# A change to a kernel

A Trainium2 kernel in raw Bass. Each change is traced through the code before it is run; then its result is given, and at the end why.

## The inputs

From the reference program:

~~~python
kernel_name = 'mk_gnn_preln_d1_gnn_r64_00b106'
_drawn_inputs = setup_inputs
def setup_inputs(seed: int=0):
    np.random.seed(seed)
    _w = jnp.asarray
    def _rec_inputs():
        import jax
        import jax.numpy as jnp
        _gk = jax.random.key(seed)
        x = -0.0003713 + 1 * jax.random.normal(jax.random.fold_in(_gk, 1), (100000, 128), jnp.float32)
        src = jax.random.randint(jax.random.fold_in(_gk, 2), (25000,), 0, 100000, jnp.int32)
        dst = jnp.minimum((100000 * jax.random.uniform(jax.random.fold_in(_gk, 3), (25000,)) ** 2.0).astype(jnp.int32), 99999)
        _o = jnp.argsort(dst, stable=True)
        src = src[_o]
        dst = dst[_o]
        return (x, src, dst)
    x, src, dst = _rec_inputs()
    def _L0_gnn_setup():
        import jax, jax.numpy as jnp
        import numpy as np
        N = 100000
        E = 15625
        D_IN = 128
        D_OUT = 128
        key = jax.random.key(seed)
        ks = jax.random.split(key, 6)
        ego_embedding = jax.random.normal(ks[0], (N, D_IN), dtype=jnp.float32)
        norm = jax.random.uniform(ks[1], (N, 1), dtype=jnp.float32)
        src = jax.random.randint(ks[2], (E,), 0, N, dtype=jnp.int32)
        dst = jax.random.randint(ks[3], (E,), 0, N, dtype=jnp.int32)
        s = 1.0 / np.sqrt(D_IN)
        W1 = jax.random.uniform(ks[4], (D_IN, D_OUT), dtype=jnp.float32, minval=-s, maxval=s)
        W2 = jax.random.uniform(ks[5], (D_IN, D_OUT), dtype=jnp.float32, minval=-s, maxval=s)
        return {'ego_embedding': ego_embedding, 'norm': norm, 'src': src, 'dst': dst, 'W1': W1, 'W2': W2}
    _L0_gnn_all = _L0_gnn_setup()
    _L0_gnn_in = {k: v for k, v in _L0_gnn_all.items() if k in ('W1', 'W2')}
    del _L0_gnn_all
    return {'x': x, 'src': src, 'dst': dst, 'L0_gnn_W1': _L0_gnn_in['W1'], 'L0_gnn_W2': _L0_gnn_in['W2']}
def setup_inputs(seed=0):
    import zlib
    import numpy as np
    out = dict(_drawn_inputs(seed))
    spreads = {}
    factors = {'L0_gnn_W2': 3.703}
    for name, (base, spread) in spreads.items():
        noise = np.random.default_rng([zlib.crc32(name.encode()), seed]).standard_normal(out[name].shape)
        drawn = base * np.exp(spread * noise) if base else spread * noise
        out[name] = jnp.asarray(drawn.astype(out[name].dtype))
    for name, factor in factors.items():
        out[name] = (out[name] * factor).astype(out[name].dtype)
    return out
~~~

## The kernel

This version passes the check below. Parts that the changes do not touch are left out, as marked.

~~~python
from contextlib import ExitStack
import numpy as np
import concourse.bass as bass
from concourse import mybir
ALU = mybir.AluOpType
ACT = mybir.ActivationFunctionType
AX = mybir.AxisListType
F32 = mybir.dt.float32
F16 = mybir.dt.float16
BF16 = mybir.dt.bfloat16
I32 = mybir.dt.int32
P = 128
D = 128
EPS = 1e-5
NORM_MIN = 1e-12
SLOPE = 0.2
TD = 16
TE = 4
TS = TD + 2 * TE
NQ = TD // 4
BUFS = 4
XBUFS = 12
UN = 12
class Step:
    def __init__(self, blk, r):
        self.blk, self.r = blk, r
    def __call__(self, d=0):
        return self.blk * UN + (self.r + d)
    def buf(self, d=0, n=BUFS):
        return (self.r + d) % n
    def dma(self, d=0, per=1, n=BUFS):
        return (self.blk * (UN // n) + ((self.r + d) // n + 1)) * (16 * per)
def gnn_preln_kernel(nc, x, src, dst, W1, W2, out):
    N = x.shape[0]
    E = src.shape[0]
    CH = P * TD
    STEPS = -(-N // CH)
    G = STEPS * TE
    assert G * P >= E and D == x.shape[1]
    LASTP = (N - (STEPS - 1) * CH) // TD
    assert (STEPS - 1) * CH + LASTP * TD == N
    Q = G // 2
    QW = 2 * P
    QF = E // QW
    QR = E - QF * QW
    assert QF == Q - 1 and 0 < QR < QW
    RW = G
    RL = E - (P - 1) * RW
    assert 0 < RL <= RW and 2 * RW + TE <= 512
    BEYOND = 1 << 17
    assert N < BEYOND
    PAD = float(1 << 20)
    AHEAD = 5
    LOOPS = (STEPS - 1 - AHEAD) // UN
    srcd = nc.dram_tensor("src_rows", [Q, QW], F32).ap()
    nfd = nc.dram_tensor("same_segment", [Q, QW], BF16).ap()
    GP = G * P
    CW = 4 * P
    padded = nc.dram_tensor("padded_edges", [2, GP], I32).ap()
    sdst = nc.dram_tensor("sorted_dst", [GP + 2, 1], I32).ap()
    ssrc = nc.dram_tensor("sorted_src", [GP + 2, 1], I32).ap()
    flagd = nc.dram_tensor("late_flag", [1, 1], I32).ap()
    lated = nc.dram_tensor("edge_rows", [Q * P, 2 * D], F32).ap()
    with ExitStack() as ctx:
        def sb(name, shape, dt=F32):
            return ctx.enter_context(nc.sbuf_tensor(name, shape, dt))
        def sem(name):
            return ctx.enter_context(nc.semaphore(name))
        def sems(name, n=BUFS):
            return [sem(f"{name}{i}") for i in range(n)]
        ident = sb("ident", [P, P])
        nident = sb("nident", [P, P])
        w1 = sb("w1", [P, D])
        w2 = sb("w2", [P, D])
        eps = sb("eps", [P, 1])
        ones = sb("ones", [1, 1])
        xin = sb("xin", [P, BUFS, TD * D])
        ybuf = sb("ybuf", [P, BUFS, TD * D])
        xo = sb("xo", [P, 2, TD * D])
        ct = sb("ct", [P, 2, 4 * D])
        xs = sb("xs", [P, XBUFS, TE, D])
        xd = sb("xd", [P, XBUFS, TE, D])
        srow = sb("srow", [P, BUFS, TE * P])
        ge = sb("ge", [P, 2, 2, TE * P], F16)
# ... lines 85 to 89 left out
        cnt = sb("cnt", [P, TE])
        deg = sb("deg", [P, TE])
        same = sb("same", [P, BUFS, TE * P], BF16)
        hs = sb("hs", [P, 2, TE, D])
        hd = sb("hd", [P, 2, TE, D])
        hdt = sb("hdt", [P, 2, TE * P])
        agg = sb("agg", [P, 2, TE * P])
        prod = sb("prod", [P, 2, TE * P])
        msg = sb("msg", [P, 2, TE * D])
        ye = sb("ye", [P, BUFS, TE * D])
        oe = sb("oe", [P, BUFS, TE, D])
        bst = sb("bst", [P, 2, TS * 3])
        mean = bst[:, :, 1::3]
        m2 = bst[:, :, 2::3]
        guard = sb("guard", [P, BUFS, TD + TE])
        sd = sb("sd", [P, 2 * TE])
        rs = sb("rs", [P, 2, 2 * TE])
        scs = sb("scs", [P, 2, 2 * TE])
        bia = sb("bia", [P, 2, 2 * TE])
        ss = sb("ss", [P, BUFS, TD + TE])
        d2 = sb("d2", [P, TD + 3 * TE])
        dd = sb("dd", [P, TD + 3 * TE])
        rd = sb("rd", [P, TD + 3 * TE])
        junk = sb("junk", [P, TD + TE, D], BF16)
        cjk = sb("cjk", [P, TE, RW], BF16)
        idx = sb("idx", [P, STEPS, 3, 2, 2], I32)
        idl = sb("idl", [P, Q, 2], I32)
        nd = sb("nd", [P, Q, 2])
# ... lines 118 to 148 left out
        pt = ctx.enter_context(nc.psum_tensor("pt", [P, 2, 512], F32))
        pu = ctx.enter_context(nc.psum_tensor("pu", [P, 2, 512], F32))
        pe_s = ctx.enter_context(nc.psum_tensor("pe_s", [P, 512], F32))
        pe_d = ctx.enter_context(nc.psum_tensor("pe_d", [P, 512], F32))
        pe_m = ctx.enter_context(nc.psum_tensor("pe_m", [P, 512], F32))
        pe_x = ctx.enter_context(nc.psum_tensor("pe_x", [P, 512], F32))
        turned = [pt[:, 0, :], pt[:, 1, :], pu[:, 0, :], pu[:, 1, :], pe_s[:], pe_d[:], pe_m[:], pe_x[:]]
        s_filled = sem("s_filled")
        s_nat = sem("s_nat")
        s_w = sem("s_w")
        s_zero = sem("s_zero")
        s_ident = sem("s_ident")
        s_iota = sem("s_iota")
        s_const = sem("s_const")
        s_ch = sem("s_ch")
        s_endc = sem("s_endc")
        s_carryrow = sem("s_carryrow")
        s_late = sem("s_late")
        s_ends = sem("s_ends")
        s_carry = sem("s_carry")
        s_firstc = sem("s_firstc")
        s_firsts = sem("s_firsts")
        s_totalrow = sem("s_totalrow")
        s_totals = sem("s_totals")
        s_natf = sem("s_natf")
        s_turn = sem("s_turn")
        s_idx = sem("s_idx")
# ... lines 176 to 194 left out
        x_loaded = sems("x_loaded")
        x_loaded2 = sems("x_loaded2_")
        same_loaded = sems("same_loaded")
        xs_got = sems("xs_got", XBUFS)
# ... lines 199 to 209 left out
        sstaged = sem("sstaged")
        bn_done = sem("bn_done")
        edge_bn_done = sem("edge_bn_done")
        sd_ready = sem("sd_ready")
        rs_chain = sem("rs_chain")
        affine_ready = sem("affine_ready")
        relu_done = sem("relu_done")
        et_done = sem("et_done")
        hdt_done = sem("hdt_done")
        scan_done = sem("scan_done")
        prod_done = sem("prod_done")
        em_done = sem("em_done")
        msg_done = sem("msg_done")
        ye_done = sem("ye_done")
        t_done = sem("t_done")
        t_evac = sem("t_evac")
        m_done = sem("m_done")
        u_evac = sem("u_evac")
        y_done = sem("y_done")
        ss_done = sem("ss_done")
        d2_ready = sem("d2_ready")
        dd_ready = sem("dd_ready")
        rd_ready = sem("rd_ready")
        f_done = sem("f_done")
        late_got = sems("late_got", 2)
        late_put = sem("late_put")
        lstaged = sem("lstaged")
        def steps(eng, do, last):
            for i in range(UN):
                do(Step(0, i), i)
            with eng.Fori(1, LOOPS) as blk:
                for r in range(UN):
                    do(Step(blk, r), None)
            for i in range(LOOPS * UN, last + 1):
                do(Step(LOOPS, i - LOOPS * UN), i)
        def has(i, d):
            return i is None or 0 <= i + d < STEPS
        def whole(n):
            return [(0, n // 16 * 16), (n // 16 * 16, n)] if n % 16 else [(0, n)]
        def chunk(t, s, i, d):
            if i is not None and i + d == STEPS - 1:
                return t[(STEPS - 1) * CH:N, :].rearrange("(p t) f -> p (t f)", t=TD), whole(LASTP)
            return t[bass.ds(s(d) * CH, CH), :].rearrange("(p t) f -> p (t f)", t=TD), whole(P)
        def more(i, d):
            return 16 * (len(whole(LASTP)) - 1) if i is not None and i + d == STEPS - 1 else 0
        block = ctx.enter_context(nc.Block())
        @block.sync
        def _(sp):
# ... lines 258 to 281 left out
            def load_srow(s, d):
                sp.dma_start(
                    srow[:, s.buf(d), :],
                    src_flat[bass.ds(s(d) * (TE * P), TE * P)].rearrange("(o w) -> o w", o=1).to_broadcast([P, TE * P]),
                ).then_inc(srow_loaded[s.buf(d)], 16)
# ... lines 287 to 290 left out
            def do(s, i):
                if has(i, 0):
                    if has(i, -4):
                        sp.wait_ge(f_done, s(-3))
                    src_rows, parts = chunk(x, s, i, 0)
                    for half, loaded in enumerate((x_loaded, x_loaded2)):
                        f = slice(half * TD * D // 2, (half + 1) * TD * D // 2)
                        for lo, hi in parts:
                            sp.dma_start(xin[lo:hi, s.buf(), f], src_rows[lo:hi, f]).then_inc(loaded[s.buf()], 16)
                    sp.dma_start(
                        same[:, s.buf(), :],
                        same_flat[bass.ds(s() * (TE * P), TE * P)].rearrange("(o w) -> o w", o=1).to_broadcast([P, TE * P]),
                    ).then_inc(same_loaded[s.buf()], 16)
                if has(i, 3):
                    if has(i, -1):
                        sp.wait_ge(ge_done, s())
                    load_srow(s, 3)
                if has(i, -4):
                    sp.wait_ge(f_done, s(-3))
                    dst_rows, parts = chunk(out, s, i, -4)
                    for lo, hi in parts:
                        sp.dma_start(dst_rows[lo:hi], xo[lo:hi, s.buf(-4, 2), :]).then_inc(out_stored[s.buf(-4)], 16)
                    sp.dma_start(lated[bass.ds(s(-4) * (2 * P), 2 * P), :].rearrange("(h p) w -> p h w", h=2),
                                 oe[:, s.buf(-4), :, :].rearrange("p (h t) f -> p h (t f)", h=2)
                                 ).then_inc(late_stored[s.buf(-4)], 16)
            steps(sp, do, STEPS + 3)
            for b in range(BUFS):
                n = len(range(b, STEPS, BUFS))
                sp.wait_ge(out_stored[b], 16 * n + (more(STEPS - 1, 0) if b == (STEPS - 1) % BUFS else 0))
                sp.wait_ge(late_stored[b], 16 * n)
        @block.gpsimd
        def _(pool):
            pool.memset(ident[:], 0.0).then_inc(s_zero, 1)
            pool.iota(iotai, pattern=[[1, QW]], base=0, channel_multiplier=0)
            pool.iota(rowi[:, 0:1], pattern=[[0, 1]], base=0, channel_multiplier=1).then_inc(s_iota, 1)
# ... lines 326 to 330 left out
            with pool.If(unsorted > 0):
# ... lines 332 to 347 left out
                def load_chunk(c):
                    pool.dma_start(crowi, padded[0, bass.ds(c * CW, CW)].rearrange("(o w) -> o w", o=1)
                                   .to_broadcast([P, CW])).then_inc(u_row, 16)
                load_chunk(0)
                with pool.Fori(1, GP // CW) as c:
# ... lines 353 to 356 left out
                def stage_group(g, b):
                    pool.tensor_copy(estage[:, b, :], ecol[:, bass.ds(g, 1), :].rearrange("p o c -> p (o c)")
                                     ).then_inc(u_staged, 1)
                def put_group(g, b, first=False, last=False):
                    if not first:
                        pool.wait_ge(u_put, g * 32)
                    pool.wait_ge(u_staged, g + 1)
                    if not last:
                        stage_group(g + 1, 1 - b)
                    for c, to in ((1, sdst), (2, ssrc)):
                        pool.indirect_dma_start(
                            out=to, out_offset=bass.IndirectOffsetOnAxis(ap=estage[:, b, 0:1], axis=0),
                            in_=estage[:, b, c:c + 1], in_offset=None, bounds_check=end_limit, oob_is_err=False,
                        ).then_inc(u_put, 16)
# ... lines 371 to 386 left out
            row_limit = pool.to_reg(N - 1)
            def gather(to, rows, index, limit, done):
                pool.indirect_dma_start(out=to, out_offset=None, in_=rows,
                                        in_offset=bass.IndirectOffsetOnAxis(ap=index, axis=0),
                                        bounds_check=limit, oob_is_err=False).then_inc(done, 16)
            def scatter(rows, index, done):
                pool.indirect_dma_start(out=out, out_offset=bass.IndirectOffsetOnAxis(ap=index, axis=0),
                                        in_=rows, in_offset=None,
                                        bounds_check=row_limit, oob_is_err=False).then_inc(done, 16)
            def stage_gather(s, d):
                pool.tensor_copy(stage[:, s.buf(d, XBUFS), :],
                                 idx[:, bass.ds(s(d), 1), 0:2, :, :].rearrange("p o a q h -> p (o a q h)")
                                 ).then_inc(staged, 1)
            def stage_scatter(s, d):
                pool.tensor_copy(sstage[:, s.buf(d), :],
                                 idx[:, bass.ds(s(d), 1), 2:3, :, :].rearrange("p o a q h -> p (o a q h)")
                                 ).then_inc(sstaged, 1)
            def gather_rows(s, i, d):
# ... lines 405 to 409 left out
                if has(i, after):
                    used = s.buf(after, XBUFS)
                    pool.wait_ge(xs_got[used], s.dma(after, TE, XBUFS))
                    pool.wait_ge(xd_got[used], s.dma(after, TE, XBUFS))
                pool.wait_ge(staged, s(d + 1))
                if has(i, d + 1):
# ... lines 416 to 424 left out
            def do(s, i):
                if has(i, AHEAD):
                    gather_rows(s, i, AHEAD)
                if has(i, -3):
                    b = s.buf(-3)
                    pool.wait_ge(f_done, s(-2))
                    pool.wait_ge(out_stored[b], s.dma(-3) + more(i, -3))
                    if has(i, -4):
                        pool.wait_ge(out_stored[s.buf(-4)], s.dma(-4))
                    if has(i, -6):
                        pool.wait_ge(scattered[s.buf(-6)], s.dma(-6, TE))
                    pool.wait_ge(sstaged, s(-2))
                    if has(i, -2):
                        stage_scatter(s, -2)
                    for k in range(TE):
                        scatter(oe[:, b, k, :], sstage[:, b, k:k + 1], scattered[b])
            steps(pool, do, STEPS + 2)
            for b in range(BUFS):
                n = len(range(b, STEPS, BUFS))
                pool.wait_ge(scattered[b], 16 * TE * n)
                pool.wait_ge(out_stored[b], 16 * n + (more(STEPS - 1, 0) if b == (STEPS - 1) % BUFS else 0))
                pool.wait_ge(late_stored[b], 16 * n)
            pool.wait_ge(s_flag, 16)
            late = pool.value_load(flagd, min_val=0, max_val=1)
            with pool.If(late > 0):
                def bring(q, b):
                    pool.tensor_copy(lstage[:, b, :], idl[:, bass.ds(q, 1), :].rearrange("p o h -> p (o h)")
                                     ).then_inc(lstaged, 1)
                    pool.dma_start(lrow[:, b, :], lated[bass.ds(q * P, P), :]).then_inc(late_got[b], 16)
                def put(q, b, times, first=False, last=False):
                    pool.wait_ge(late_got[b], times * 16 + 16)
                    if not first:
                        pool.wait_ge(late_put, q * 32)
                    pool.wait_ge(lstaged, q + 1)
                    if not last:
                        bring(q + 1, 1 - b)
                    for h in range(2):
                        scatter(lrow[:, b, h * D:(h + 1) * D], lstage[:, b, h:h + 1], late_put)
                bring(0, 0)
                put(0, 0, 0, first=True)
                with pool.Fori(0, Q // 2 - 1) as half:
                    put(half * 2 + 1, 1, half)
                    put(half * 2 + 2, 0, half + 1)
                put(Q - 1, 1, Q // 2 - 1, last=True)
                pool.wait_ge(late_put, 32 * Q)
            pool.nop()
        @block.vector
        def _(dve):
            link = [0]
            def chain(ins):
                link[0] += 1
                ins.then_inc(s_ch, 1)
                dve.wait_ge(s_ch, link[0])
# ... lines 478 to 481 left out
            dve.memset(nat[:, 3, :], 0).then_inc(s_filled, 1)
            dve.memset(eps[:], EPS)
            dve.memset(ones[:], 1.0)
            dve.memset(rows, 0.0)
            dve.memset(onesq, 1.0)
            dve.memset(guard[:], NORM_MIN * NORM_MIN)
            dve.memset(d2[:], 1.0)
            dve.wait_ge(s_iota, 1)
            dve.tensor_scalar(ioq, iotai[0:Q, :], 1.0, None, ALU.add)
            chain(dve.tensor_scalar(rowi[:, 1:2], rowi[:, 0:1], 1, None, ALU.logical_shift_right))
            dve.tensor_scalar(lim[:], rowi[:, 1:2], float(CH), float(CH - 1), ALU.mult, ALU.add)
            dve.wait_ge(s_ident, 1)
            dve.tensor_scalar(nident[:], ident[:], -1.0, None, ALU.mult).then_inc(s_const, 1)
            dve.wait_ge(s_nat, 16 * (6 + 3 * len(whole(QF))))
            dve.scalar_tensor_tensor(flf, nat[:, 1, :], 0.0, nat[:, 0, :], ALU.add, ALU.is_gt, accum_out=ucol[:]
                                     ).then_inc(s_unsorted, 1)
            def local(chain):
                dve.tensor_copy(natf[:, 0, :], nat[:, 3, :])
                chain(dve.tensor_copy(df, nat[:, 0, :]))
                dve.tensor_scalar(natf[:, 1, :], df, float(N - 1), None, ALU.min)
                chain(dve.tensor_tensor(nf, nat[:, 0, :], nat[:, 1, :], ALU.is_equal))
                dve.tensor_tensor(nl, nat[:, 0, :], nat[:, 2, :], ALU.is_equal)
                dve.tensor_copy(nf16[:], nf)
                chain(dve.tensor_tensor_scan(cloc, nf, onesq, 0.0, ALU.mult, ALU.add))
                dve.tensor_copy(endc[:, 0:1], cloc[:, QW - 1:QW])
                dve.tensor_copy(endc[:, 2:3], nf[:, 0:1])
                dve.scalar_tensor_tensor(endc[:, 1:2], cloc[:, QW - 1:QW], float(QW), nf[:, 0:1],
                                         ALU.is_equal, ALU.mult)
                chain(dve.tensor_tensor(fsm, cloc, ioq, ALU.is_equal))
                chain(dve.tensor_scalar(flf, df, lim[:, 0:1], None, ALU.is_gt))
                chain(dve.tensor_tensor(natf[:, 7, :], flf, nl, ALU.max))
                chain(dve.scalar_tensor_tensor(natf[:, 3, :], natf[:, 7, :], PAD, df, ALU.mult, ALU.add))
                chain(dve.tensor_scalar(natf[:, 7, :], flf, -1.0, 1.0, ALU.mult, ALU.add))
                chain(dve.tensor_tensor(flf, natf[:, 7, :], nl, ALU.max))
                chain(dve.scalar_tensor_tensor(natf[:, 4, :], flf, PAD, df, ALU.mult, ALU.add))
                chain(dve.tensor_scalar(flf, natf[:, 4, :], float(N), None, ALU.is_lt))
                chain(dve.tensor_reduce(endc[:, 4:5], flf, AX.X, ALU.max))
            dve.wait_ge(s_unsorted, 1)
            local(chain)
            dve.wait_ge(s_urow, 1)
            chain(dve.tensor_reduce(umax[:], pe_x[0:1, 0:Q], AX.X, ALU.max))
            dve.tensor_scalar(ufli[:], umax[:], 1.0, None, ALU.min).then_inc(s_uflag, 1)
            dve.wait_ge(s_uflag, 1)
            unsorted = dve.value_load(ufli[:], min_val=0, max_val=1)
            with dve.If(unsorted > 0):
                ulink = [0]
                def uchain(ins, after=0):
                    ulink[0] += 1
                    ins.then_inc(u_ch, 1)
                    dve.wait_ge(u_ch, ulink[0] + after)
# ... lines 532 to 545 left out
                with dve.Fori(0, GP // CW) as c:
# ... lines 547 to 555 left out
                    for k in range(4):
                        dve.wait_ge(u_ch, c * each + (before + 1 + G + k))
                        dve.scalar_tensor_tensor(cjunk, crowf, dcf[:, bass.ds(c * 4 + k, 1)], masks[:, k, :],
                                                 ALU.is_equal, ALU.mult, accum_out=tie[:, k:k + 1]).then_inc(u_ch, 1)
                    dve.wait_ge(u_ch, c * each + (before + 1 + G + 4))
                    dve.tensor_tensor(rank, rank, cacc, ALU.add).then_inc(u_ch, 1)
                    dve.wait_ge(u_ch, c * each + (before + 2 + G + 4))
                    dve.tensor_tensor(rank[:, bass.ds(c * 4, 4)], rank[:, bass.ds(c * 4, 4)], tie, ALU.add
                                      ).then_inc(u_ch, 1)
                dve.wait_ge(u_ch, GP // CW * each + before)
                dve.tensor_scalar(ecol[:, :, 0], rank, 1.0, None, ALU.add).then_inc(u_rank, 1)
                dve.wait_ge(u_rank, 1)
                dve.wait_ge(u_back, 96)
# ... lines 569 to 581 left out
            chain(dve.tensor_tensor_scan(rows[0:1, 3, 0:Q], rows[0:1, 1, 0:Q], rows[0:1, 0, 0:Q], 0.0,
                                         ALU.mult, ALU.add))
            dve.tensor_tensor(rows[0:1, 4, 1:Q], rows[0:1, 2, 1:Q], rows[0:1, 3, 0:Q - 1], ALU.mult).then_inc(s_carryrow, 1)
            dve.wait_ge(s_carry, 1)
            chain(dve.tensor_copy(flr[:], pe_d[0:Q, 0:1]))
# ... lines 587 to 597 left out
            dve.tensor_tensor_scan(rows[0:1, 8, Q - 1::-1], rows[0:1, 7, Q - 1::-1], rows[0:1, 6, Q - 1::-1], 0.0,
                                   ALU.mult, ALU.add).then_inc(s_totalrow, 1)
            dve.wait_ge(s_totals, 1)
            chain(dve.tensor_copy(flr[:], pe_d[0:Q, 0:1]))
# ... lines 602 to 619 left out
            dve.tensor_scalar(ftab[:, 0, :], fdp[:, 0, :], 32.0, None, ALU.mult)
            dve.tensor_scalar(ftab[:, 1, :], fdp[:, 1, :], 0.25, None, ALU.mult).then_inc(s_ftab, 1)
            ndf = nd[:].rearrange("p q h -> p (q h)")
            s4f = s4[:].rearrange("p q h -> p (q h)")
            def row_masks(s, d, i=None):
                h = s.buf(d, 2)
                dve.wait_ge(srow_loaded[s.buf(d)], s.dma(d))
                if i is None or i + d >= 2:
                    dve.wait_ge(lk_done, s(d - 1) * 2)
                dve.tensor_scalar(ge[:, h, 0, :], srow[:, s.buf(d), :], first[:, 0:1], None, ALU.is_ge)
                dve.tensor_scalar(ge[:, h, 1, :], srow[:, s.buf(d), :], first[:, 0:1], None, ALU.is_equal
                                  ).then_inc(ge_done, 1)
            def count_one(s, d, half, k):
                if k == 0:
                    dve.wait_ge(lk_done, s(d) * 2 + (half + 1))
                one = dve.tensor_scalar(cjk[:, half * 2 + k, :], pe_x[:, k * RW:(k + 1) * RW],
                                        s4f[:, bass.ds(s(d) * TE + (half * 2 + k), 1)], None,
                                        ALU.is_equal, ALU.add, accum_out=cnt[:, half * 2 + k:half * 2 + k + 1])
                if k == 1:
                    one.then_inc(cnt_done, 1)
            def degrees(s, d):
                dve.wait_ge(cnt_done, s(d) * 2 + 2)
                dve.scalar_tensor_tensor(deg[:], cnt[:], 1.0, pe_x[:, 2 * RW:2 * RW + TE], ALU.max, ALU.add
                                         ).then_inc(dg_chain, 1)
                dve.wait_ge(dg_chain, s(d + 1))
                dve.tensor_tensor(d2[:, TD + TE:TD + 2 * TE], deg[:], ndf[:, bass.ds(s(d) * TE, TE)], ALU.mult
                                  ).then_inc(dg_done, 1)
# ... lines 647 to 657 left out
            dve.reciprocal(rd[:], dd[:]).then_inc(rd_ready, 1)
            degrees(Step(0, 0), 1)
            def row_pair(s, d, at, rows):
                return dve.bn_stats(bst[:, s.buf(d, 2), at * 3:(at + 2) * 3], rows)
            def stats_dense(s, d, first, last, i=None):
                b = s.buf(d)
                if first == 0:
                    dve.wait_ge(x_loaded[b], s.dma(d) + more(i, d))
                for t in range(first, last, 2):
                    if t == TD // 2:
                        dve.wait_ge(x_loaded2[b], s.dma(d) + more(i, d))
                    pair = row_pair(s, d, t, xin[:, b, t * D:(t + 2) * D].rearrange("p (r f) -> p f r", r=2))
                if last == TD:
                    pair.then_inc(bn_done, 1)
            def stats_edges(s, d, k):
                e = s.buf(d, XBUFS)
                at = k % 2 * 2
                if k == 0:
                    dve.wait_ge(xs_got[e], s.dma(d, TE, XBUFS))
                if k == 2:
                    dve.wait_ge(xd_got[e], s.dma(d, TE, XBUFS))
                rows_in = (xs, xd)[k // 2]
                pair = row_pair(s, d, TD + 2 * k, rows_in[:, e, at:at + 2, :].rearrange("p r f -> p f r"))
                if k == 3:
                    pair.then_inc(edge_bn_done, 1)
            def stats_guard(s, d):
                dve.wait_ge(bn_done, s(d + 1))
                dve.tensor_scalar(guard[:, s.buf(d), 0:TD], m2[:, s.buf(d, 2), 0:TD], NORM_MIN * NORM_MIN / D,
                                  EPS * NORM_MIN * NORM_MIN, ALU.mult, ALU.add)
            def out_edges(s, first, last):
                b, e = s.buf(-2), s.buf(-2, XBUFS)
                for t in range(first, last):
                    dve.scalar_tensor_tensor(oe[:, b, t, :], ye[:, b, t * D:(t + 1) * D], rd[:, TD + t:TD + t + 1],
                                             xd[:, e, t, :], ALU.mult, ALU.add)
            def out_dense(s, first, last):
                b = s.buf(-2)
                for t in range(first, last):
                    f = slice(t * D, (t + 1) * D)
                    row = dve.scalar_tensor_tensor(xo[:, s.buf(-2, 2), f], ybuf[:, b, f], rd[:, t:t + 1],
                                                   xin[:, b, f], ALU.mult, ALU.add)
                if last == TD:
                    row.then_inc(f_done, 1)
            def leaky_quarter(s, q):
                yq = ybuf[:, s.buf(-1), q * 512:(q + 1) * 512]
                done = dve.scalar_tensor_tensor(yq, yq, SLOPE, yq, ALU.mult, ALU.max)
                if q == 3:
                    done.then_inc(y_done, 1)
            stats_dense(Step(0, 0), 0, 0, TD, 0)
            for k in range(4):
                stats_edges(Step(0, 0), 0, k)
            stats_guard(Step(0, 0), 0)
            def do(s, i):
                if has(i, -1):
                    b, h, hp = s.buf(-1), s.buf(-1, 2), s.buf(-2, 2)
                    dve.wait_ge(et_done, s())
                    dve.wait_ge(same_loaded[b], s.dma(-1))
                    if has(i, -3):
                        dve.wait_ge(em_done, s(-2))
                    if i == 1:
                        start = 0.0
                    else:
                        dve.wait_ge(scan_done, s(-1))
                        start = agg[:, hp, TE * P - 1:TE * P]
                    dve.tensor_tensor_scan(agg[:, h, :], same[:, b, :], pe_s[:], start, ALU.mult, ALU.add
                                           ).then_inc(scan_done, 1)
                if has(i, 0):
# ... lines 724 to 728 left out
                if has(i, -1):
                    hh = s.buf(-1, 2)
                    dve.wait_ge(scan_done, s())
                    dve.wait_ge(hdt_done, s())
                    dve.tensor_tensor(prod[:, hh, :], agg[:, hh, :], hdt[:, hh, :], ALU.mult).then_inc(prod_done, 1)
                if has(i, 0):
                    dve.wait_ge(rs_chain, s() * 2 + 1)
                    dve.wait_ge(rd_ready, s(1))
                    dve.tensor_tensor(scs[:, h, :], rs[:, h, :], rd[:, TD + TE:TD + 3 * TE], ALU.mult).then_inc(rs_chain, 1)
                    dve.wait_ge(rs_chain, s() * 2 + 2)
                    dve.scalar_tensor_tensor(bia[:, h, :], mean[:, h, TD:TS], -1.0, scs[:, h, :], ALU.mult, ALU.mult
                                             ).then_inc(affine_ready, 1)
                if has(i, -1):
                    dve.wait_ge(u_evac, s() * NQ)
                    leaky_quarter(s, 0)
                if has(i, 2):
                    count_one(s, 2, 0, 0)
                if has(i, -1):
                    leaky_quarter(s, 1)
                if has(i, 2):
                    count_one(s, 2, 0, 1)
                if has(i, -2):
                    dve.wait_ge(ss_done, s(-1))
                    dve.tensor_tensor(d2[:, 0:TD + TE], ss[:, s.buf(-2), :], guard[:, s.buf(-2), :], ALU.max
                                      ).then_inc(d2_ready, 1)
                if has(i, 1):
                    if has(i, -1):
                        dve.wait_ge(t_done, s() * NQ)
                    stats_dense(s, 1, 0, 4, i)
                if has(i, -1):
                    leaky_quarter(s, 2)
                if has(i, 1):
                    stats_dense(s, 1, 4, 8, i)
                if has(i, -1):
                    leaky_quarter(s, 3)
                if has(i, 1):
                    stats_dense(s, 1, 8, TD, i)
                dve.wait_ge(dd_ready, s(2))
                dve.reciprocal(rd[:], dd[:]).then_inc(rd_ready, 1)
                if has(i, 1):
                    stats_guard(s, 1)
                if has(i, -2):
                    dve.wait_ge(rd_ready, s(2))
                    if has(i, -6):
                        dve.wait_ge(scattered[s.buf(-2)], s.dma(-6, TE))
                        dve.wait_ge(late_stored[s.buf(-2)], s.dma(-6))
                    if has(i, -4):
                        dve.wait_ge(out_stored[s.buf(-4)], s.dma(-4))
                for k in range(4):
                    if has(i, -2):
                        if k < 2:
                            out_edges(s, k * 2, k * 2 + 2)
                        else:
                            out_dense(s, k * 2 - 4, k * 2 - 2)
                    if has(i, 1):
                        stats_edges(s, 1, k)
                for k in range(2):
                    if has(i, -2):
                        out_dense(s, 4 + 3 * k, 7 + 3 * k)
                    if has(i, 2):
                        count_one(s, 2, 1, k)
                if has(i, -2):
                    out_dense(s, 10, 13)
                if has(i, 2):
                    degrees(s, 2)
                if has(i, -2):
                    out_dense(s, 13, TD)
                if has(i, 3):
                    row_masks(s, 3)
                if has(i, -1):
                    mb = msg[:, s.buf(-1, 2), :]
                    dve.wait_ge(msg_done, s())
                    dve.scalar_tensor_tensor(ye[:, s.buf(-1), :], mb, SLOPE, mb, ALU.mult, ALU.max
                                             ).then_inc(ye_done, 1)
            steps(dve, do, STEPS + 1)
        @block.scalar
        def _(act):
            act.wait_ge(dg_done, 1)
            act.activation(dd[:], d2[:], ACT.Sqrt).then_inc(dd_ready, 1)
            def do(s, i):
                def relu_quarter(q):
                    act.wait_ge(t_done, s() * NQ + (q + 1))
                    if q >= 2 or has(i, -1):
                        act.wait_ge(m_done, s() * NQ + (q - 1))
                    act.activation(ct[:, q % 2, :], pt[:, q % 2, :], ACT.Relu).then_inc(t_evac, 1)
                def copy_quarter(q):
                    act.wait_ge(m_done, s() * NQ + (q + 1))
                    act.copy(ybuf[:, s.buf(), q * 512:(q + 1) * 512], pu[:, q % 2, :]).then_inc(u_evac, 1)
                def relu_rows(to, rows, scale, bias):
                    for t in range(TE):
                        last = act.activation(to[:, t, :], rows[:, t, :], ACT.Relu, bias=bias[:, t:t + 1],
                                              scale=scale[:, t:t + 1])
                    return last
                def squares(d, first, last):
                    b = s.buf(d)
                    for t in range(first, last):
                        act.activation(junk[:, t, :], ybuf[:, b, t * D:(t + 1) * D], ACT.Square,
                                       accum_out=ss[:, b, t:t + 1])
# ... lines 827 to 832 left out
                if has(i, -1):
                    act.wait_ge(et_done, s())
                    if has(i, -3):
                        act.wait_ge(em_done, s(-2))
                        act.wait_ge(prod_done, s(-2))
                    act.copy(hdt[:, s.buf(-1, 2), :], pe_d[:]).then_inc(hdt_done, 1)
                if has(i, 0):
                    relu_quarter(0)
# ... lines 841 to 874 left out
                if has(i, -1):
                    act.wait_ge(em_done, s())
                    if has(i, -3):
                        act.wait_ge(ye_done, s(-2))
                    act.copy(msg[:, s.buf(-1, 2), :], pe_m[:]).then_inc(msg_done, 1)
                    act.wait_ge(y_done, s())
                    squares(-1, 0, 3)
                if has(i, 0):
                    copy_quarter(2)
                if has(i, -1):
                    squares(-1, 3, 5)
                if has(i, 0):
                    copy_quarter(3)
                if has(i, -1):
                    squares(-1, 5, 10)
            steps(act, do, STEPS + 1)
        @block.tensor
        def _(pe):
            pe.wait_ge(s_const, 1)
            pe.wait_ge(s_unsorted, 1)
            pe.matmul(pe_x[0:1, 0:Q], ucol[:, 0:1], ident[0:Q, 0:Q], start=True, stop=True).then_inc(s_urow, 1)
            pe.wait_ge(s_endc, 1)
            for a, row in enumerate((0, 1, 3, 4)):
                for h in range(2):
                    last = pe.transpose(turned[a][:, h * P:h * P + Q], natf[:, row, h * P:(h + 1) * P], ident[0:Q, 0:Q])
            last.then_inc(s_turn, 1)
            for k, c in enumerate((0, 1, 2, 4)):
                last = pe.matmul(pe_s[0:1, k * P:k * P + Q], endc[:, c:c + 1], ident[0:Q, 0:Q], start=True, stop=True)
            last.then_inc(s_ends, 1)
            pe.wait_ge(s_carryrow, 1)
            pe.matmul(pe_d[0:Q, 0:1], rows[0:1, 4, 0:Q], ones[0:1, 0:1], start=True, stop=True).then_inc(s_carry, 1)
            pe.wait_ge(s_firstc, 1)
            for k in range(2):
                last = pe.matmul(pe_s[0:1, k * P:k * P + Q], endc[:, 5 + k:6 + k], ident[0:Q, 0:Q], start=True, stop=True)
            last.then_inc(s_firsts, 1)
            pe.wait_ge(s_totalrow, 1)
            pe.matmul(pe_d[0:Q, 0:1], rows[0:1, 8, 1:Q + 1], ones[0:1, 0:1], start=True, stop=True).then_inc(s_totals, 1)
            pe.wait_ge(s_natf, 1)
            for h in range(2):
                last = pe.transpose(turned[4][:, h * P:h * P + Q], natf[:, 7, h * P:(h + 1) * P], ident[0:Q, 0:Q])
            last.then_inc(s_turn, 1)
            pe.wait_ge(s_idx, 2)
            pe.wait_ge(s_ftab, 1)
            pe.wait_ge(s_w, 32)
            def lookup(s, d, half, i=None):
                h = s.buf(d, 2)
                if half == 0:
                    pe.wait_ge(ge_done, s(d + 1))
                    if i is None or i + d > 0:
                        pe.wait_ge(dg_chain, s(d))
                if half or i is None or i + d > 0:
                    pe.wait_ge(cnt_done, s(d) * 2 + half)
                for k in range(2):
                    edges = slice((half * 2 + k) * P, (half * 2 + k + 1) * P)
                    for part in range(2):
                        last = pe.matmul(pe_x[:, k * RW:(k + 1) * RW], ge[:, h, 0, edges], ftab[:, part, :],
                                         start=part == 0, stop=part == 1)
                if half:
                    for k in range(TE):
                        last = pe.matmul(pe_x[:, 2 * RW + k:2 * RW + k + 1], ge[:, h, 1, k * P:(k + 1) * P], fcar[:],
                                         start=True, stop=True)
                last.then_inc(lk_done, 1)
            for d in range(2):
                for half in range(2):
                    lookup(Step(0, 0), d, half, 0)
            def do(s, i):
                def turn_quarter(q):
                    if q >= 2 or has(i, -1):
                        pe.wait_ge(t_evac, s() * NQ + (q - 1))
                    for t in range(4):
                        f = slice(t * D, (t + 1) * D)
                        col = q * 4 + t
                        pe.matmul(pt[:, q % 2, f], xin[:, s.buf(), col * D:(col + 1) * D], ident[:],
                                  is_transpose=True, start=True, stop=False)
                        last = pe.matmul(pt[:, q % 2, f], mean[:, s.buf(0, 2), col:col + 1].to_broadcast([P, D]),
                                         nident[:], start=False, stop=True)
                    last.then_inc(t_done, 1)
                def mul_quarter(q):
                    pe.wait_ge(t_evac, s() * NQ + (q + 1))
                    if q >= 2 or has(i, -1):
                        pe.wait_ge(u_evac, s() * NQ + (q - 1))
                    for t in range(4):
                        f = slice(t * D, (t + 1) * D)
                        last = pe.matmul(pu[:, q % 2, f], ct[:, q % 2, f], w1[:], start=True, stop=True)
                    last.then_inc(m_done, 1)
                if has(i, 0):
                    pe.wait_ge(bn_done, s(1))
                    turn_quarter(0)
                    turn_quarter(1)
                    mul_quarter(0)
                if has(i, 2):
                    lookup(s, 2, 0)
                if has(i, 0):
                    turn_quarter(2)
                    mul_quarter(1)
                    turn_quarter(3)
                if has(i, -1):
                    h = s.buf(-1, 2)
                    pe.wait_ge(hdt_done, s())
                    pe.wait_ge(prod_done, s())
                    if has(i, -2):
                        pe.wait_ge(msg_done, s(-1))
                    for t in range(TE):
                        f = slice(t * D, (t + 1) * D)
                        pe.matmul(pe_m[:, f], hdt[:, h, f], w1[:], start=True, stop=False)
                        pe.matmul(pe_m[:, f], agg[:, h, f], w1[:], start=False, stop=False)
                        last = pe.matmul(pe_m[:, f], prod[:, h, f], w2[:], start=False, stop=True)
                    last.then_inc(em_done, 1)
                if has(i, 2):
                    lookup(s, 2, 1)
                if has(i, 0):
                    mul_quarter(2)
                    mul_quarter(3)
                    h = s.buf(0, 2)
                    pe.wait_ge(relu_done, s(1))
                    if has(i, -1):
                        pe.wait_ge(scan_done, s())
                        pe.wait_ge(hdt_done, s())
                    for t in range(TE):
                        f = slice(t * D, (t + 1) * D)
                        pe.transpose(pe_s[:, f], hs[:, h, t, :], ident[:])
                        last = pe.transpose(pe_d[:, f], hd[:, h, t, :], ident[:])
                    last.then_inc(et_done, 1)
            steps(pe, do, STEPS)
def kernel(**inputs):
    import concourse.bacc as bacc
    from concourse.bass_utils import run_bass_kernel_spmd
    nc = bacc.Bacc("TRN2", target_bir_lowering=False, num_devices=1)
    arrays, args = {}, []
    for name in ("x", "src", "dst", "L0_gnn_W1", "L0_gnn_W2"):
        a = np.ascontiguousarray(inputs[name])
        arrays[f"in_{name}"] = a
        args.append(nc.dram_tensor(f"in_{name}", a.shape, mybir.dt.from_np(a.dtype), kind="ExternalInput").ap())
    out = nc.dram_tensor("out", arrays["in_x"].shape, F32, kind="ExternalOutput").ap()
# ... lines 1009 to 1012 left out
~~~

## The check

Each version is built for the chip and then run in the instruction-level simulator with its race detector on. The run must end, and the outputs must be finite and agree with the reference within bounds. A version can fail by a data race, a semaphore race, a deadlock, NaN or inf, wrong values, a read of memory that it has not written, or a refusal by the build. The simulator fills memory that was never written with NaN and refuses most reads of bytes that still belong to an earlier tile.

## Change 1, to the kernel above

~~~diff
--- before.py
+++ after.py
@@ -69,7 +69,10 @@
         def sems(name, n=BUFS):
             return [sem(f"{name}{i}") for i in range(n)]
         ident = sb("ident", [P, P])
-        nident = sb("nident", [P, P])
+        identb = sb("identb", [P, P], BF16)
+        pick = sb("pick", [3 * TD, TD])
+        pickb = sb("pickb", [3 * TD, TD], BF16)
+        mt = sb("mt", [3 * TD, P], BF16)
         w1 = sb("w1", [P, D])
         w2 = sb("w2", [P, D])
         eps = sb("eps", [P, 1])
@@ -99,6 +102,8 @@
         ye = sb("ye", [P, BUFS, TE * D])
         oe = sb("oe", [P, BUFS, TE, D])
         bst = sb("bst", [P, 2, TS * 3])
+        parts = [bst[:, h, 0:TD * 3].bitcast(BF16)[:, 1::2] for h in range(2)]
+        upper = bst[:, :, 0:TD * 3].rearrange("p b (t w) -> p b w t", w=3)
         mean = bst[:, :, 1::3]
         m2 = bst[:, :, 2::3]
         guard = sb("guard", [P, BUFS, TD + TE])
@@ -160,6 +165,7 @@
         s_ident = sem("s_ident")
         s_iota = sem("s_iota")
         s_const = sem("s_const")
+        s_pick = sem("s_pick")
         s_ch = sem("s_ch")
         s_endc = sem("s_endc")
         s_carryrow = sem("s_carryrow")
@@ -221,6 +227,10 @@
         em_done = sem("em_done")
         msg_done = sem("msg_done")
         ye_done = sem("ye_done")
+        rest_done = sem("rest_done")
+        parts_done = sem("parts_done")
+        mt_done = sem("mt_done")
+        mt_evac = sem("mt_evac")
         t_done = sem("t_done")
         t_evac = sem("t_evac")
         m_done = sem("m_done")
@@ -491,7 +501,8 @@
             chain(dve.tensor_scalar(rowi[:, 1:2], rowi[:, 0:1], 1, None, ALU.logical_shift_right))
             dve.tensor_scalar(lim[:], rowi[:, 1:2], float(CH), float(CH - 1), ALU.mult, ALU.add)
             dve.wait_ge(s_ident, 1)
-            dve.tensor_scalar(nident[:], ident[:], -1.0, None, ALU.mult).then_inc(s_const, 1)
+            thirds = ident[0:3 * TD, 0:3 * TD].rearrange("p (t w) -> p t w", w=3)
+            dve.tensor_reduce(pick[:], thirds, AX.X, ALU.add, negate=True).then_inc(s_const, 1)
             dve.wait_ge(s_nat, 16 * (6 + 3 * len(whole(QF))))
             dve.scalar_tensor_tensor(flf, nat[:, 1, :], 0.0, nat[:, 0, :], ALU.add, ALU.is_gt, accum_out=ucol[:]
                                      ).then_inc(s_unsorted, 1)
@@ -684,6 +695,14 @@
                 dve.wait_ge(bn_done, s(d + 1))
                 dve.tensor_scalar(guard[:, s.buf(d), 0:TD], m2[:, s.buf(d, 2), 0:TD], NORM_MIN * NORM_MIN / D,
                                   EPS * NORM_MIN * NORM_MIN, ALU.mult, ALU.add)
+            def mean_rest(s, d, k):
+                b = s.buf(d, 2)
+                dve.wait_ge(bn_done, s(d + 1))
+                if k:
+                    dve.wait_ge(rest_done, s(d + 1))
+                word, to = ((mean[:, b, 0:TD], upper[:, b, 0, :]), (upper[:, b, 0, :], upper[:, b, 2, :]))[k]
+                high = bst[:, b, 0:TD * 3].bitcast(BF16)[:, (3 if k == 0 else 1)::6]
+                dve.tensor_tensor(to, word, high, ALU.subtract).then_inc((rest_done, parts_done)[k], 1)
             def out_edges(s, first, last):
                 b, e = s.buf(-2), s.buf(-2, XBUFS)
                 for t in range(first, last):
@@ -706,6 +725,8 @@
             for k in range(4):
                 stats_edges(Step(0, 0), 0, k)
             stats_guard(Step(0, 0), 0)
+            for k in range(2):
+                mean_rest(Step(0, 0), 0, k)
             def do(s, i):
                 if has(i, -1):
                     b, h, hp = s.buf(-1), s.buf(-1, 2), s.buf(-2, 2)
@@ -753,7 +774,7 @@
                                       ).then_inc(d2_ready, 1)
                 if has(i, 1):
                     if has(i, -1):
-                        dve.wait_ge(t_done, s() * NQ)
+                        dve.wait_ge(mt_done, s())
                     stats_dense(s, 1, 0, 4, i)
                 if has(i, -1):
                     leaky_quarter(s, 2)
@@ -767,6 +788,7 @@
                 dve.reciprocal(rd[:], dd[:]).then_inc(rd_ready, 1)
                 if has(i, 1):
                     stats_guard(s, 1)
+                    mean_rest(s, 1, 0)
                 if has(i, -2):
                     dve.wait_ge(rd_ready, s(2))
                     if has(i, -6):
@@ -782,6 +804,8 @@
                             out_dense(s, k * 2 - 4, k * 2 - 2)
                     if has(i, 1):
                         stats_edges(s, 1, k)
+                        if k == 0:
+                            mean_rest(s, 1, 1)
                 for k in range(2):
                     if has(i, -2):
                         out_dense(s, 4 + 3 * k, 7 + 3 * k)
@@ -803,8 +827,15 @@
             steps(dve, do, STEPS + 1)
         @block.scalar
         def _(act):
+            act.wait_ge(s_const, 1)
+            act.copy(identb[:], ident[:])
+            act.copy(pickb[:], pick[:]).then_inc(s_pick, 1)
+            def copy_means(s, d):
+                act.wait_ge(mt_done, s(d + 1))
+                act.copy(mt[:], pe_m[0:3 * TD, 0:P]).then_inc(mt_evac, 1)
             act.wait_ge(dg_done, 1)
             act.activation(dd[:], d2[:], ACT.Sqrt).then_inc(dd_ready, 1)
+            copy_means(Step(0, 0), 0)
             def do(s, i):
                 def relu_quarter(q):
                     act.wait_ge(t_done, s() * NQ + (q + 1))
@@ -885,6 +916,8 @@
                     squares(-1, 3, 5)
                 if has(i, 0):
                     copy_quarter(3)
+                if has(i, 1):
+                    copy_means(s, 1)
                 if has(i, -1):
                     squares(-1, 5, 10)
             steps(act, do, STEPS + 1)
@@ -937,6 +970,11 @@
             for d in range(2):
                 for half in range(2):
                     lookup(Step(0, 0), d, half, 0)
+            def turn_means(s, d):
+                pe.wait_ge(parts_done, s(d + 1))
+                pe.matmul(pe_m[0:3 * TD, 0:P], parts[s.buf(d, 2)], identb[:], start=True, stop=True).then_inc(mt_done, 1)
+            pe.wait_ge(s_pick, 1)
+            turn_means(Step(0, 0), 0)
             def do(s, i):
                 def turn_quarter(q):
                     if q >= 2 or has(i, -1):
@@ -946,8 +984,9 @@
                         col = q * 4 + t
                         pe.matmul(pt[:, q % 2, f], xin[:, s.buf(), col * D:(col + 1) * D], ident[:],
                                   is_transpose=True, start=True, stop=False)
-                        last = pe.matmul(pt[:, q % 2, f], mean[:, s.buf(0, 2), col:col + 1].to_broadcast([P, D]),
-                                         nident[:], start=False, stop=True)
+                        if q == 0 and t == 0:
+                            pe.wait_ge(mt_evac, s(1))
+                        last = pe.matmul(pt[:, q % 2, f], pickb[:, col:col + 1].to_broadcast([3 * TD, P]), mt[:], start=False, stop=True)
                     last.then_inc(t_done, 1)
                 def mul_quarter(q):
                     pe.wait_ge(t_evac, s() * NQ + (q + 1))
@@ -958,7 +997,8 @@
                         last = pe.matmul(pu[:, q % 2, f], ct[:, q % 2, f], w1[:], start=True, stop=True)
                     last.then_inc(m_done, 1)
                 if has(i, 0):
-                    pe.wait_ge(bn_done, s(1))
+                    pe.wait_ge(x_loaded[s.buf()], s.dma() + more(i, 0))
+                    pe.wait_ge(x_loaded2[s.buf()], s.dma() + more(i, 0))
                     turn_quarter(0)
                     turn_quarter(1)
                     mul_quarter(0)
@@ -985,6 +1025,11 @@
                 if has(i, 0):
                     mul_quarter(2)
                     mul_quarter(3)
+                if has(i, 1):
+                    if has(i, -1):
+                        pe.wait_ge(msg_done, s())
+                    turn_means(s, 1)
+                if has(i, 0):
                     h = s.buf(0, 2)
                     pe.wait_ge(relu_done, s(1))
                     if has(i, -1):
~~~

### Trace

1. The diff in order.
 - SBUF: `nident` goes. `identb` [128,128] bf16, `pick` [48,16] fp32, `pickb` [48,16] bf16 and `mt` [48,128] bf16 arrive.
 - Views of `bst`: `parts[h]`, the high bf16 half of words 0..47; `upper`, words by (w, t).
 - Semaphores: `s_pick`, `rest_done`, `parts_done`, `mt_done`, `mt_evac`.
 - Vector setup: `tensor_reduce` makes `pick` and increments `s_const`.
 - Vector: `mean_rest` k=0,1 overwrites words 0 and 2; the wait on `t_done` before `stats_dense` becomes one on `mt_done`.
 - Scalar: makes `identb` and `pickb`; `copy_means` moves `pe_m` to `mt`.
 - Tensor: `turn_means` writes `pe_m[0:48, 0:128]`; the mean matmul uses `pickb` and `mt`; the `bn_done` wait becomes waits on `x_loaded`, `x_loaded2` and `mt_evac`.

2. Space and names. Per partition 256+64+32+256 = 608 bytes arrive and 512 leave: growth is 96 bytes. Five semaphores are added; the full count is partly left out. `parts` is also assigned in the sync engine's `do` (`src_rows, parts = chunk(...)`), but that is local to that function, so `turn_means` still sees the list. No printed line still uses `nident`.

3. Is the arithmetic the same? Row t occupies words 3t, 3t+1 (mean), 3t+2 (m2). As bf16 halves, word 0's high half is index 1 and word 1's is index 3, so `3::6` is the mean's high half and `1::6` is word 0's. k=0: word 0 = mean − high(mean). k=1: word 2 = word 0 − high(word 0). The high halves of the three words then sum to the mean with about 24 significand bits, since each truncation takes eight. The count in word 0 is gone before `parts` is read. `pick[p,t]` sums ident[p, 3t..3t+2], negated: −1 where p//3 = t, giving [48,16]. `parts.T @ identb` is [48,128]; its values are already bf16, so the cast into `mt` is exact. `pickb` column broadcast [48,128] as lhsT with `mt` gives out[m,n] = −(sum of three parts) = −mean[n], as the old `nident` product did.

4. Operand legality. `parts` starts 2 bytes into a word with step 2; the Trainium skill allows a bf16 operand at any multiple of 2 bytes. The stationary operand has 48 columns and the output spans partitions 0..47 from 0 within one bank. Vector inputs of `mean_rest` both start at partition 0; output is fp32. Scalar reads PSUM as fp32 and writes bf16 to SBUF. The fp32 transpose with `start=True` sets the has_written bits, so the following bf16 matmul with `start=False` adds in fp32. Whether the builder takes `negate=True` is not shown by any printed line.

5. Is m2 still needed when k=1 destroys it? `stats_guard(s, 1)` reads m2 columns 0..15 earlier on Vector. The other uses printed are `mean[:, h, TD:TS]`, beyond word 47; the scalar reads at 827 to 832 are left out. The earlier read comes before k=0 on Vector, and k=1 waits for k=0's `rest_done` before its write, so that wait covers the read too. Same-engine reads after writes carry waits: `bn_done` s+2 before k=0, `rest_done` s+2 before k=1.

6. `bst` reuse. Does replacing `t_done` open an overwrite? Trip 0 writes slot 1, first use. Trip 1 writes slot 0 after `mt_done` >= 1, the prologue's `turn_means`. Trip 20 writes slot 1 (step 21), last read by `turn_means` of step 19, whose increment makes `mt_done` 20; the wait is for 20. `turn_quarter` no longer reads `bst`, so the matmul on `parts` is the only PE reader to protect.

7. The old `t_done` wait might also have guarded `xin`. Sync reloads `xin` after `f_done`. For step s that follows `y_done`, before it `u_evac` for all four quarters, `m_done`, `t_evac` and `t_done`. The chain remains without the removed line.

8. `xin` read by Tensor without `bn_done`. The new waits ask `s.dma() + more(i, 0)`: step 0, 16; step 4, 32. STEPS is 49 and LASTP = (100000−98304)/16 = 106, parts 0:96 and 96:106, so step 48 in slot 0 reaches 13·16+16 = 224 on each semaphore, matching the wait. Can a later load meet the wait early? The next load of the slot needs `f_done` of this step, which follows these very matmuls.

9. Setup reads of `pt`: the first transpose precedes the `mt_evac` wait. It follows the prologue `turn_means` on PE, which waited `parts_done` 1, issued by Vector after all setup. So dropping `bn_done` costs nothing there.

10. `mt`, single buffer. Trip s reads it after `mt_evac` >= s+1. Scalar rewrites it in trip s after `mt_done` >= s+2, and that matmul sits after all four `turn_quarter` calls; matmuls complete in program order per the Trainium skill. Trip 0: wait 1, rewrite after 2. Trip 48: wait 49, no rewrite.

11. `pe_m` shared with messages. In trip s, the message matmuls, then `msg_done` >= s (the copy of step s−1), then `turn_means` writes. Scalar reads for `mt_evac` s+2. Trip s+1's first `turn_quarter` waits s+2 before its message matmuls. Trip 49 has no turn, but the last `turn_means` was in trip 47 and trip 48 waited on it. No two groups are open together in the bank.

12. A cycle? In trip s Tensor waits `msg_done` s: Scalar needs `em_done` s, already issued, and `ye_done` s−2 from an older trip. Tensor then waits `parts_done` s+2: Vector reaches it needing `mt_done` s, `dd_ready` s+2 and `xs_got` of step s+1. `et_done` s, the one Vector wants, belongs to trip s−1. `lk_done` for the second half comes from a lookup before `turn_means`. Scalar's `copy_means` waits only that matmul, after `copy_quarter(3)`, which PE's earlier `mul_quarter(3)` feeds. Lines 841 to 874 on Scalar are left out, but they precede `copy_means`, and PE's later `relu_done` wait looks back at them. Prologue: Scalar gives `dd_ready` before blocking in `copy_means(0)`, so Vector proceeds to `parts_done` 1. No loop forms.

13. First reads: `identb` and `pickb` are written on FIFO Scalar after `s_const`; `s_pick` rides on the second, and Tensor waits for it. `pick` is finished by the instruction that raises `s_const`.

14. Weighing: no fault appears on the printed lines. The riskiest new access is the shared `pe_m` bank, closed by `pe.wait_ge(msg_done, s())` on one side and `pe.wait_ge(mt_evac, s(1))` on the other. The residual doubt is the builder's acceptance of the views and hidden Scalar lines. The forecast is a pass.

Verdict before the run: it passes the check (chance of passing: 85 in 100).

### Result

The version passed the check. It also gave the right result on a Trainium2 chip.

## Why change 1 passed

A near version was refused by the build:

~~~text
AssertionError: ran out of SBUF while allocating tensor nd (dt.float32[128, 98, 2]); need 784B, have 624B (base=228720, top=229344)
  line 1054, in kernel: gnn_preln_kernel(nc, *args, out)
  line 122, in gnn_preln_kernel: nd = sb("nd", [P, Q, 2])
  line 66, in sb: return ctx.enter_context(nc.sbuf_tensor(name, shape, dt))
~~~

From that version to this one:

~~~diff
--- before.py
+++ after.py
@@ -72,5 +72,5 @@
         identb = sb("identb", [P, P], BF16)
         pick = sb("pick", [3 * TD, TD])
-        pickb = sb("pickb", [3 * TD, TD, P], BF16)
+        pickb = sb("pickb", [3 * TD, TD], BF16)
         mt = sb("mt", [3 * TD, P], BF16)
         w1 = sb("w1", [P, D])
@@ -725,7 +725,7 @@
             for k in range(4):
                 stats_edges(Step(0, 0), 0, k)
-            mean_rest(Step(0, 0), 0, 0)
             stats_guard(Step(0, 0), 0)
-            mean_rest(Step(0, 0), 0, 1)
+            for k in range(2):
+                mean_rest(Step(0, 0), 0, k)
             def do(s, i):
                 if has(i, -1):
@@ -788,6 +788,6 @@
                 dve.reciprocal(rd[:], dd[:]).then_inc(rd_ready, 1)
                 if has(i, 1):
+                    stats_guard(s, 1)
                     mean_rest(s, 1, 0)
-                    stats_guard(s, 1)
                 if has(i, -2):
                     dve.wait_ge(rd_ready, s(2))
@@ -830,5 +830,5 @@
             act.wait_ge(s_const, 1)
             act.copy(identb[:], ident[:])
-            act.copy(pickb[:], pick[:].unsqueeze(2).to_broadcast([3 * TD, TD, P])).then_inc(s_pick, 1)
+            act.copy(pickb[:], pick[:]).then_inc(s_pick, 1)
             def copy_means(s, d):
                 act.wait_ge(mt_done, s(d + 1))
@@ -987,5 +987,5 @@
                         if q == 0 and t == 0:
                             pe.wait_ge(mt_evac, s(1))
-                        last = pe.matmul(pt[:, q % 2, f], pickb[:, col, :], mt[:], start=False, stop=True)
+                        last = pe.matmul(pt[:, q % 2, f], pickb[:, col:col + 1].to_broadcast([3 * TD, P]), mt[:], start=False, stop=True)
                     last.then_inc(t_done, 1)
                 def mul_quarter(q):
~~~

The easiest place to break was SBUF space, and `pickb = sb("pickb", [3 * TD, TD], BF16)` keeps it small. It holds one column per dense row, 16 × 2 = 32 bytes per partition; `pickb[:, col:col + 1].to_broadcast([3 * TD, P])` makes the 128 stationary columns when the matmul reads them.

The near version stored that broadcast: `[3 * TD, TD, P]`, 16 × 128 × 2 = 4096 bytes. It used 48 partitions, but the allocator reserves the bytes on all 128. It stopped at `nd`: 784 bytes needed, 229344 − 228720 = 624 left. The 4064 bytes saved put the base at 224656; after `nd`, about 3,900 bytes remain for later tensors. The reordered `stats_guard` and `mean_rest` calls cost no space.

The deciding rule is the message's: a tensor must fit below `top`. That top, 229344, is an address 32 bytes below 224 KiB, the active size that the Trainium skill's SBUF page gives; the message does not show where allocation starts, so it does not contradict the roughly 208 KiB that the page calls usable.

The ordering holds by code: `pe.wait_ge(mt_evac, s(1))` guards `mt`, `pe.wait_ge(msg_done, s())` guards `pe_m`, and `dve.wait_ge(mt_done, s())` guards `bst`. Removing any of these is not run.

The trace in hindsight. The forecast was right. Step 2 decided the space: 608 bytes arrive and 512 leave, so 96 more, recounted; it formed no total against the limit, so it did not show how tight the space was. Steps 6, 10 and 11 decided the ordering, and their counts hold: `mt_done` 20 at trip 20, `mt_evac` 49 at trip 48, last `turn_means` in trip 47. Step 8's 224 also holds.

Steps 5 and 12 rested partly on left-out Scalar lines. The result settles the doubts of steps 4 and 14: the build took `negate=True`, the strided bf16 views and the broadcast operand, and the hidden lines caused no failure in the check.

To carry over. When a change adds a constant operand for a matmul, compute its bytes per partition as declared, however few partitions it uses, and check whether it is stored expanded or broadcast at the read.
